# Layer-norm row statistics moved one segment earlier, with two rows in the first one-hot segment

A Trainium2 kernel in raw Bass, reviewed for correctness before it was run.

## The reference

~~~python
import numpy as np
import jax
import jax.numpy as jnp
def _softmax(x, axis=-1):
    return jax.nn.softmax(x, axis=axis)
def _gelu(x):
    return jax.nn.gelu(x, approximate=True)
def _silu(x):
    return jax.nn.silu(x)
def _sigmoid(x):
    return jax.nn.sigmoid(x)
def _layernorm(x, axis=-1, eps=1e-05):
    m = jnp.mean(x, axis=axis, keepdims=True)
    v = jnp.var(x, axis=axis, keepdims=True)
    return (x - m) / jnp.sqrt(v + eps)
def _scatter_add(tgt, idx, src, axis=0):
    return tgt.at[idx].add(src)
def _segment_sum(src, seg, n):
    return jax.ops.segment_sum(src, seg, n)
kernel_name = 'mk_gps_d1_gnn_r32_6d92fe'
def setup_inputs(seed: int=0):
    np.random.seed(seed)
    _w = jnp.asarray
    def _rec_inputs():
        import jax
        import jax.numpy as jnp
        _gk = jax.random.key(seed)
        x = -0.0003019 + 1 * jax.random.normal(jax.random.fold_in(_gk, 1), (625, 1024), jnp.float32)
        src = jax.random.randint(jax.random.fold_in(_gk, 2), (10000,), 0, 625, jnp.int32)
        dst = jax.random.randint(jax.random.fold_in(_gk, 3), (10000,), 0, 625, jnp.int32)
        _o = jnp.argsort(dst, stable=True)
        src = src[_o]
        dst = dst[_o]
        return (x, src, dst)
    x, src, dst = _rec_inputs()
    def _L0_gnn_setup():
        import jax, jax.numpy as jnp
        import numpy as np
        N, IN_FEAT, OUT_FEAT, HEADS, E = (625, 1024, 256, 4, 10000)
        NEG_SLOPE = 0.2
        key = jax.random.key(seed)
        k1, k2, k3, k4, k5, k6 = jax.random.split(key, 6)
        h = jax.random.normal(k1, (N, IN_FEAT), dtype=jnp.float32)
        src = jax.random.randint(k2, (E,), 0, N, dtype=jnp.int32)
        dst = jax.random.randint(k3, (E,), 0, N, dtype=jnp.int32)
        W = jax.random.normal(k4, (HEADS, IN_FEAT, OUT_FEAT), dtype=jnp.float32) * (1.0 / np.sqrt(IN_FEAT))
        a_l = jax.random.normal(k5, (HEADS, OUT_FEAT), dtype=jnp.float32) * (1.0 / np.sqrt(OUT_FEAT))
        a_r = jax.random.normal(k6, (HEADS, OUT_FEAT), dtype=jnp.float32) * (1.0 / np.sqrt(OUT_FEAT))
        return {'h': h, 'W': W, 'a_l': a_l, 'a_r': a_r, 'src': src, 'dst': dst}
    _L0_gnn_all = _L0_gnn_setup()
    _L0_gnn_in = {k: v for k, v in _L0_gnn_all.items() if k in ('W', 'a_l', 'a_r')}
    del _L0_gnn_all
    def _L0_mix_setup():
        import jax, jax.numpy as jnp
        import numpy as np
        B, S, D_MODEL, N_HEADS = (4, 256, 1024, 16)
        D_K = D_MODEL // N_HEADS
        key = jax.random.key(seed)
        k1, k2, k3 = jax.random.split(key, 3)
        x = jax.random.normal(k1, (B, S, D_MODEL), dtype=jnp.float32)
        w_qkv = jax.random.normal(k2, (D_MODEL, 3 * D_MODEL), dtype=jnp.float32) * (1.0 / np.sqrt(D_MODEL))
        w_o = jax.random.normal(k3, (D_MODEL, D_MODEL), dtype=jnp.float32) * (1.0 / np.sqrt(D_MODEL))
        return {'x': x, 'w_qkv': w_qkv, 'w_o': w_o}
    _L0_mix_all = _L0_mix_setup()
    _L0_mix_in = {k: v for k, v in _L0_mix_all.items() if k in ('w_qkv', 'w_o')}
    del _L0_mix_all
    def _L0_ffn_setup():
        import jax, jax.numpy as jnp
        import numpy as np
        IN_FEATURES = 1024
        OUT_FEATURES = 1024
        B, S = (8, 128)
        key = jax.random.key(seed)
        kx, kw = jax.random.split(key)
        x = jax.random.normal(kx, (B, S, IN_FEATURES), dtype=jnp.float32)
        weight = jax.random.normal(kw, (OUT_FEATURES, IN_FEATURES), dtype=jnp.float32) * 0.1
        bias = jnp.zeros((OUT_FEATURES,), dtype=jnp.float32)
        return {'x': x, 'weight': weight, 'bias': bias}
    _L0_ffn_all = _L0_ffn_setup()
    _L0_ffn_in = {k: v for k, v in _L0_ffn_all.items() if k in ('weight', 'bias')}
    del _L0_ffn_all
    return {'x': x, 'src': src, 'dst': dst, 'L0_gnn_W': _L0_gnn_in['W'], 'L0_gnn_a_l': _L0_gnn_in['a_l'], 'L0_gnn_a_r': _L0_gnn_in['a_r'], 'L0_mix_w_qkv': _L0_mix_in['w_qkv'], 'L0_mix_w_o': _L0_mix_in['w_o'], 'L0_ffn_weight': _L0_ffn_in['weight'], 'L0_ffn_bias': _L0_ffn_in['bias']}
def reference(x, src, dst, L0_gnn_W, L0_gnn_a_l, L0_gnn_a_r, L0_mix_w_qkv, L0_mix_w_o, L0_ffn_weight, L0_ffn_bias):
    import jax
    import jax.numpy as jnp
    def _L0_gnn_ref(h, W, a_l, a_r, src, dst):
        import jax, jax.numpy as jnp
        import numpy as np
        N, IN_FEAT, OUT_FEAT, HEADS, E = (625, 1024, 256, 4, 10000)
        NEG_SLOPE = 0.2
        z = jnp.einsum('ni,hif->nhf', h, W)
        el = jnp.einsum('nhf,hf->nh', z, a_l)
        er = jnp.einsum('nhf,hf->nh', z, a_r)
        e = jax.nn.leaky_relu(el[src] + er[dst], NEG_SLOPE)
        m = jax.ops.segment_max(e, dst, num_segments=N)
        ex = jnp.exp(e - m[dst])
        s = jax.ops.segment_sum(ex, dst, num_segments=N)
        alpha = ex / s[dst]
        out = jax.ops.segment_sum(alpha[:, :, None] * z[src], dst, num_segments=N)
        return out.reshape(N, HEADS * OUT_FEAT)
    def _L0_mix_ref(x, w_qkv, w_o):
        import jax, jax.numpy as jnp
        import numpy as np
        B, S, D_MODEL, N_HEADS = (4, 256, 1024, 16)
        D_K = D_MODEL // N_HEADS
        b, s, dm = x.shape
        h, d = (N_HEADS, D_K)
        qkv = (x @ w_qkv).reshape(b, s, 3, h, d)
        q, k, v = (qkv[:, :, 0], qkv[:, :, 1], qkv[:, :, 2])
        q = jax.nn.elu(q) + 1.0
        k = jax.nn.elu(k) + 1.0
        kv = jnp.einsum('bnhd,bnhf->bhdf', k, v)
        k_sum = k.sum(axis=1)
        numerator = jnp.einsum('bnhd,bhdf->bnhf', q, kv)
        denominator = jnp.einsum('bnhd,bhd->bnh', q, k_sum)[..., None] + 1e-06
        attn = (numerator / denominator).reshape(b, s, dm)
        return attn @ w_o
    def _L0_ffn_ref(x, weight, bias):
        import jax, jax.numpy as jnp
        import numpy as np
        IN_FEATURES = 1024
        OUT_FEATURES = 1024
        B, S = (8, 128)
        w_scale = jnp.mean(jnp.abs(weight))
        q_weight = jnp.sign(weight) * (jnp.abs(weight) > 0.5 * w_scale).astype(weight.dtype)
        i_scale = jnp.max(jnp.abs(x)) / 127.0
        q_input = jnp.clip(jnp.round(x / i_scale), -128.0, 127.0)
        out = jnp.einsum('bsk,ok->bso', q_input, q_weight) * w_scale * i_scale
        out = out + bias
        return out
    xn = _layernorm(x, axis=-1)
    x = x + _L0_gnn_ref(xn, L0_gnn_W, L0_gnn_a_l, L0_gnn_a_r, src, dst) + _L0_mix_ref(xn[None], L0_mix_w_qkv, L0_mix_w_o)[0]
    x = x + _L0_ffn_ref(_layernorm(x, axis=-1)[None], L0_ffn_weight, L0_ffn_bias)[0]
    return x
_drawn_inputs = setup_inputs
def setup_inputs(seed=0):
    import zlib
    import numpy as np
    out = dict(_drawn_inputs(seed))
    spreads = {'L0_ffn_bias': (0.0, 0.1)}
    factors = {}
    for name, (base, spread) in spreads.items():
        noise = np.random.default_rng([zlib.crc32(name.encode()), seed]).standard_normal(out[name].shape)
        drawn = base * np.exp(spread * noise) if base else spread * noise
        out[name] = jnp.asarray(drawn.astype(out[name].dtype))
    for name, factor in factors.items():
        out[name] = (out[name] * factor).astype(out[name].dtype)
    return out
~~~

## The kernel before

This version passed the check below.

Parts that the change does not touch are left out, as marked.

~~~python
import concourse.bass as bass
from concourse import mybir
from contextlib import ExitStack
def gps_layer(nc, x, edges, a_lr, weights, ffn_weights, bias, out):
    f32, f32r, bf16 = mybir.dt.float32, mybir.dt.float32r, mybir.dt.bfloat16
    f16, i16, i32, fp8 = mybir.dt.float16, mybir.dt.int16, mybir.dt.int32, mybir.dt.float8e4
    ALU, ACT = mybir.AluOpType, mybir.ActivationFunctionType
    AX = mybir.AxisListType
    ds = bass.ds
    N, D = x.shape
    P = 125
    NT = N // P
    KT = D // 128
    HEADS, F = 4, 256
    CH = 512
    DK, PAIR = 64, 128
    NPAIR = D // PAIR
    HP = NPAIR // 2
    E = edges.shape[1]
    ET = E // P
    SEG = ET // NT
    RING = SEG // 2
    STATS_AT = [0, 1, 2, 3, 6, 7, 8, 9, 10]
    QUAD = 4
    HALF = (N + 1) // 2 + 1
    NPAD = 2 * ((N + 1) // 2)
    BASE = 4096
    GROUP_SEGS = [(0, 1), (2, 3), (4,)]
    NG = len(GROUP_SEGS)
    assert max(len(g) for g in GROUP_SEGS) * SEG * P < BASE and NT * P == N and ET * P == E
    MAGIC = 12582912.0
    NEG = -1.0e38
    NEG_FLOOR = -4.0e37
    SLOPE, LN_EPS, DEN_EPS = 0.2, 1e-5, 1e-6
    Z_CH, KV_CH, Q_CH = 2, 4, 2
    RQ = (Z_CH + KV_CH) * KT
    UPS = 2 * NT
    NU = D // CH * KT
    ctx = ExitStack()
    with ctx:
        base = (nc.sbuf_base + 31) // 32 * 32
        AREA = 60480
        RAW, WHI, WLO = 126016, 134208, 142400
        KVO, CNT, MSK, ELB, GAT = 150592, 154752, 161024, 167296, 172320
        PHI, TERN, TMP, FRAW, IOTA, END = 174752, 184992, 193184, 203424, 207520, 208800
        ctx.enter_context(nc.sbuf_tensor("arena", [128, END], mybir.dt.uint8))
        def at(name, shape, dtype, offset):
            return nc.alloc_sbuf_tensor_at(name, shape, dtype, offset=base + offset)
        def sb(name, shape, dtype=f32):
            return ctx.enter_context(nc.sbuf_tensor(name, shape, dtype))
        x_sb = at("x_sb", [P, NT, D], f32, 0)
        act_hi = at("act_hi", [128, KT, N], f32r, 20480)
        act_lo = at("act_lo", [128, KT, N], f32r, 40480)
        z_hi = at("z_hi", [P, NT, D], f32r, AREA)
        z_lo = at("z_lo", [P, NT, D], f32r, AREA + 20480)
        k_sb = at("k_sb", [P, NT, CH], f32, AREA + 40960)
        v_sb = at("v_sb", [P, NT, HP, PAIR + 1], f32, AREA + 51200)
        onehot_dst = at("onehot_dst", [P, RING, NPAD], bf16, AREA)
        onehot_src = at("onehot_src", [P, RING, HALF], bf16, AREA + 20032)
        csum = at("csum", [P, NT, HALF], f32, AREA + 32768)
        row_t_sb = at("row_t_sb", [128, 2, 4, P], f32, AREA + 40960)
        alr = at("alr", [P, 2, D], f32, AREA + 48512)
        edge_i = at("edge_i", [P, 2, ET], i32, AREA + 56704)
        half_i = at("half_i", [P, 2, ET], i32, AREA + 57344)
        dst_f = at("dst_f", [P, ET], f32, AREA + 57984)
        src_half = at("src_half", [P, ET], f32, AREA + 58304)
        src_worth = at("src_worth", [P, ET], f32, AREA + 58624)
        wo_hi = at("wo_hi", [128, KT, D], f32r, AREA)
        wo_lo = at("wo_lo", [128, KT, D], f32r, AREA + 32768)
        w_raw = at("w_raw", [128, QUAD, CH], f32, RAW)
        w_hi = at("w_hi", [128, QUAD, CH], f32r, WHI)
        w_lo = at("w_lo", [128, QUAD, CH], f32r, WLO)
        tern = at("tern", [128, KT, D], fp8, TERN)
        kv_blocks = at("kv_blocks", [128, NPAIR, PAIR + 2], f32, KVO)
        counts = at("counts", [P, NT, NPAD], i16, CNT)
        no_edge = at("no_edge", [P, NT, NPAD], bf16, MSK)
        el_rows = at("el_rows", [P, 2, N], f32, ELB)
        q_t = at("q_t", [128, NPAIR, N], f32, CNT)
        packed = at("packed", [P, NG, NT, HALF], f32, GAT)
        score = at("score", [P, 2, N], f32, GAT)
        exp_a = at("exp_a", [P, N], f32, GAT + 5024)
        exp_b = at("exp_b", [P, N], f32, GAT + 7552)
        prob = at("prob", [P, 2, N], f32, GAT + 10080)
        pt_hi = at("pt_hi", [P, NT, P], f32r, GAT + 15104)
        pt_lo = at("pt_lo", [P, NT, P], f32r, GAT + 17632)
        diag = at("diag", [P, 2, NT, P], f32, GAT + 10080)
        junk = at("junk", [P, F], f32, GAT)
        centred = at("centred", [P, NT, D], f32, RAW)
        phi_q = at("phi_q", [P, NT, CH], f32, PHI)
        f_raw = at("f_raw", [128, 2, CH], f32, FRAW)
        above = at("above", [128, 2, CH], fp8, IOTA)
        bias_sb = at("bias_sb", [P, D], f32, PHI)
        quant_t = at("quant_t", [128, 2, KT, 128], bf16, PHI + 4096)
        tmp = at("tmp", [P, NT, CH], f32, TMP)
        unpack = at("unpack", [P, NT, HALF], f32, TMP)
        rows = at("rows", [P, 2, D], f32, TMP)
        iota = at("iota", [P, NPAD], f16, IOTA)
        ident = sb("ident", [128, 128])
# ... lines 99 to 109 left out
        gmax = sb("gmax", [1, 1])
        abs_sum = sb("abs_sum", [128, NU + 1])
        scales = sb("scales", [128, 8])
        ps = ctx.enter_context(nc.psum_tensor("ps", [128, 8, 512], f32))
        pt_ps = ps[:, 5:7, :].rearrange("p b (c q) -> p (b c) q", q=128)
        AGG = 7
        def sem(name):
            return ctx.enter_context(nc.semaphore(name))
        edges_in, alr_in, bias_in = sem("edges_in"), sem("alr_in"), sem("bias_in")
        row_t_in = sem("row_t_in")
        x_in = [sem(f"x_in{t}") for t in range(NT)]
        raw_in = [sem(f"raw_in{s}") for s in range(QUAD)]
        f_in = [sem(f"f_in{s}") for s in range(2)]
# ... lines 123 to 127 left out
        bank_free = sem("bank_free")
        ln_a, ln_std = sem("ln_a"), sem("ln_std")
        row_mid, row_ready, row_t = sem("row_mid"), sem("row_ready"), sem("row_t")
        act_ready = sem("act_ready")
# ... lines 132 to 156 left out
        LNS = 10
        ELS = 4
        EL0 = 1 + Z_CH * NT * ELS
        QT_STEP = 2 * KT - NT
        TERN_FIRST = 6
        NUNIT = HEADS * NT
        UNIT_STEPS = [5, 6, 7, 9, 10, 11, 12, 13, 14, 15]
        EL_STEP = 3
        def unit(u):
            return u // NT, u % NT
        def stream_q(i):
            return RQ + i if i < QUAD else RQ + QUAD + 2 * (i - QUAD) + 1
        def stream_o(i):
            return RQ + QUAD + 2 * i if i < NU - QUAD else RQ + NU + i
        NSTREAM = RQ + 2 * NU
        EARLY = RQ + QUAD
        block = ctx.enter_context(nc.Block())
        @block.sync
        def _(sp):
            sp.dma_start(edge_i[:], edges.rearrange("a (p t) -> p a t", p=P)).then_inc(edges_in, 16)
            for t in range(NT):
                sp.dma_start(x_sb[:, t, :], x[t * P:(t + 1) * P, :]).then_inc(x_in[t], 16)
            for s in range(QUAD):
                sp.dma_start(w_raw[:, s, :], weights[s]).then_inc(raw_in[s], 16)
# ... lines 181 to 186 left out
            for s in range(2):
                sp.dma_start(f_raw[:, s, :], ffn_weights[s]).then_inc(f_in[s], 16)
            with sp.Fori(1, NU // 2) as h:
                for s in range(2):
                    sp.wait_ge(f_abs, h * 2 + (s - 1))
                    sp.dma_start(f_raw[:, s, :], ffn_weights[ds(h * 2 + s, 1)].rearrange("a p n -> p (a n)"))\
                      .then_inc(f_in[s], 16)
            for s in range(2):
                sp.wait_ge(f_abs, NU + s - 1)
                sp.dma_start(f_raw[:, s, :], ffn_weights[s]).then_inc(f_in[s], 16)
            QA = EARLY // QUAD + 1
            with sp.Fori(1, QA) as q:
                load_quad(q)
            with sp.Fori(QA, NSTREAM // QUAD) as q:
                load_quad(q)
                for s in range(2):
                    u = (q - QA) * 2 + (s + 2)
                    sp.wait_ge(f_tern, u - 1)
                    sp.dma_start(f_raw[:, s, :], ffn_weights[ds(u, 1)].rearrange("a p n -> p (a n)"))\
                      .then_inc(f_in[s], 16)
            for u in range(2 + 2 * (NSTREAM // QUAD - QA), NU):
                sp.wait_ge(f_tern, u - 1)
                sp.dma_start(f_raw[:, u % 2, :], ffn_weights[u]).then_inc(f_in[u % 2], 16)
# ... lines 210 to 218 left out
        def _(pool):
            pool.iota(iota[:], [[1, NPAD]], base=0, channel_multiplier=0,
                      allow_small_or_imprecise_dtypes=True).then_inc(consts, 1)
            pool.memset(zeros[:], 0.0).then_inc(consts, 1)
            pool.memset(ones[:], 1.0).then_inc(consts, 1)
            pool.memset(ident[:], 0.0).then_inc(consts, 1)
            pool.wait_ge(consts, 4)
            pool.affine_select(out=ident[:], in_=ident[:], compare_op=ALU.not_equal, fill=1.0, base=0,
                               pattern=[[-1, 128]], channel_multiplier=1).then_inc(consts, 1)
            pool.memset(kv_blocks[:], 0.0).then_inc(kv_zero, 1)
            def lo_quad(q):
                for s in range(QUAD):
                    pool.wait_ge(w_hi_ready, q * QUAD + (s + 1))
                    pool.tensor_tensor(w_lo[:, s, :], w_raw[:, s, :], w_hi[:, s, :].bitcast(f32),
                                       ALU.subtract).then_inc(w_ready, 1)
            lo_quad(0)
            for t in range(NT):
                for b in range(2):
                    pool.wait_ge(row_t_in, 2 * t + b + 1)
                    sl = (slice(None), slice(4 * b, 4 * b + 4), slice(t * P, (t + 1) * P))
                    pool.tensor_tensor(act_lo[sl], row_t_sb[:, b, :, :], act_hi[sl].bitcast(f32),
                                       ALU.subtract).then_inc(act_ready, 1)
            with pool.Fori(1, EARLY // QUAD) as q:
                lo_quad(q)
            def lo_q(i):
                pool.wait_ge(w_hi_ready, stream_q(i) + 1)
                pool.tensor_tensor(w_lo[:, i % QUAD, :], w_raw[:, stream_q(i) % QUAD, :],
                                   w_hi[:, i % QUAD, :].bitcast(f32), ALU.subtract).then_inc(w_ready, 1)
            def lo_o(i):
                c, k = i // KT, i % KT
                pool.wait_ge(w_hi_ready, stream_o(i) + 1)
                pool.tensor_tensor(wo_lo[:, k, c * CH:(c + 1) * CH], w_raw[:, stream_o(i) % QUAD, :],
                                   wo_hi[:, k, c * CH:(c + 1) * CH].bitcast(f32),
                                   ALU.subtract).then_inc(w_ready, 1)
            for i in range(NU):
                lo_o(i)
                if i + QUAD < NU:
                    lo_q(i + QUAD)
            pool.wait_ge(bias_in, 16)
            for t in range(NT):
                pool.wait_ge(centred_in, t + 1)
                pool.tensor_tensor(x_sb[:, t, :], x_sb[:, t, :], bias_sb[:], ALU.add).then_inc(biased, 1)
        @block.scalar
        def _(act):
            def hi_unit(slot):
                act.activation(w_hi[:, slot, :], w_raw[:, slot, :], ACT.Copy).then_inc(w_hi_ready, 1)
            def row(t):
                act.wait_ge(ln_a, LNS * t + 5)
                act.activation(ln[:, t, 1:2], ln[:, t, 0:1], ACT.Sqrt).then_inc(ln_std, 1)
                if t >= 2:
                    act.wait_ge(row_t, 2 * (t - 1))
                act.activation(rows[:, t % 2, :], x_sb[:, t, :], ACT.Identity, bias=ln[:, t, 7:8]).then_inc(row_mid, 1)
                act.wait_ge(row_mid, t + 1)
                act.wait_ge(ln_a, LNS * (t + 1))
                act.activation(rows[:, t % 2, :], rows[:, t % 2, :], ACT.Identity, scale=ln[:, t, 6:7])\
                   .then_inc(row_ready, 1)
            def split_rows(t):
                for b in range(2):
                    src = pt_ps[:, 4 * b:4 * b + 4, :P]
                    act.wait_ge(row_t, 2 * t + b + 1)
                    act.activation(act_hi[:, 4 * b:4 * b + 4, t * P:(t + 1) * P], src, ACT.Copy)
                    if t >= 1:
                        act.wait_ge(act_ready, 2 * (t - 1) + b + 1)
                    act.activation(row_t_sb[:, b, :, :], src, ACT.Copy).then_inc(row_t_in, 1)
            def copy_counts(g):
                for nt in range(NT):
                    act.wait_ge(count_done, g * NT + nt + 1)
                    act.activation(packed[:, g, nt, :], ps[:P, nt, :HALF], ACT.Copy).then_inc(bank_free, 1)
            def abs_of(pair):
                for u in (2 * pair, 2 * pair + 1):
                    act.wait_ge(f_in[u % 2], 16 * (u // 2 + 1))
                    act.activation(f_raw[:, u % 2, :], f_raw[:, u % 2, :], ACT.Abs,
                                   accum_out=abs_sum[:, u:u + 1]).then_inc(f_abs, 1)
            row(0)
            for s in range(QUAD):
                act.wait_ge(raw_in[s], 16)
                hi_unit(s)
            abs_of(0)
            for t in range(NT):
                split_rows(t)
                if t + 1 < NT:
                    abs_of(t * 2 + 1)
                    row(t + 1)
                    if t < NT - 2:
                        abs_of(t * 2 + 2)
                if t in (0, 2):
                    copy_counts(t // 2)
            copy_counts(2)
            def step_split(ci, k, q):
                s = k % QUAD
                act.wait_ge(raw_in[s], q * 16 + 16)
                if k < KT - 1:
                    act.wait_ge(w_used, ci * (KT - 1) + (k + 1))
                else:
                    act.wait_ge(proj_done, ci * NT + NT)
                hi_unit(s)
            with act.Fori(0, Z_CH) as c:
                for k in range(KT - 1):
                    step_split(c, k, c * 2 + (k // QUAD + 1))
                for nt in range(NT):
                    act.wait_ge(proj_done, c * NT + (nt + 1))
                    act.wait_ge(z_used, c * NT + (nt + 1))
                    act.activation(tmp[:, nt, :], ps[:P, nt, :], ACT.Copy).then_inc(bank_free, 1)
                step_split(c, KT - 1, c * 2 + 2)
                for nt in range(NT):
                    act.wait_ge(bank_free, (c + NG) * NT + (nt + 1))
                    act.activation(z_hi[:, nt, ds(c * CH, CH)], tmp[:, nt, :], ACT.Copy).then_inc(z_hi_ready, 1)
            def phi(dst, ci, round_, between=None):
                def exp(nt):
                    act.wait_ge(kq_min, round_ * NT + (nt + 1))
                    act.activation(dst[:, nt, :], dst[:, nt, :], ACT.Exp).then_inc(kq_exp, 1)
                for nt in range(NT):
                    act.wait_ge(proj_done, ci * NT + (nt + 1))
                    act.wait_ge(kq_ready, round_ * NT + (nt + 1))
                    act.activation(tmp[:, nt, :], ps[:P, nt, :], ACT.Copy).then_inc(bank_free, 1)
                    if nt >= 1:
                        exp(nt - 1)
                if between:
                    between()
                exp(NT - 1)
            def exps_of(u, un):
                b = u % 2
                act.wait_ge(st, un * 6 + 6)
                act.wait_ge(pr, un * 2 + 1)
                act.activation(exp_a[:], score[:, b, :], ACT.Exp, bias=sm[:, u, 2:3]).then_inc(exps, 1)
                act.activation(exp_b[:], score[:, b, :], ACT.Exp, bias=sm[:, u, 3:4], scale=SLOPE).then_inc(exps, 1)
            with act.Fori(0, 2) as j:
                for g in range(2 * KT):
                    if g == EL_STEP + 1:
                        for a in range(2):
                            act.wait_ge(el_ps, j * 2 + (a + 1))
                            act.activation(el_rows[:, a, :].rearrange("p (c q) -> p c q", q=P),
                                           pt_ps[:P, 0:NT, :P], ACT.Copy).then_inc(el_free, 1)
                        exps_of(0, j * UPS)
                    if g in UNIT_STEPS:
                        u = UNIT_STEPS.index(g)
                        act.wait_ge(pt_done, j * UPS + (u + 1))
                        act.wait_ge(agg_done, j * UPS + (u + 1))
                        act.activation(pt_hi[:], pt_ps[:P, 0:NT, :P], ACT.Copy).then_inc(pt_hi_ready, 1)
                        if u + 1 < UPS:
                            exps_of(u + 1, j * UPS + (u + 1))
                    def split():
                        ci = j * 2 + (Z_CH + g // KT)
                        step_split(ci, g % KT, ci * 2 + (g % KT // QUAD + 1))
                    if g == KT - 1:
                        phi(k_sb, j * 2 + Z_CH, j, split)
                    elif g == 2 * KT - 1:
                        for nt in range(NT):
                            act.wait_ge(proj_done, (j * 2 + (Z_CH + 1)) * NT + (nt + 1))
                            act.wait_ge(ones_v, 1)
                            act.wait_ge(kv_done, j * 2 + 1)
                            act.activation(v_sb[:, nt, :, 0:PAIR],
                                           ps[:P, nt, :].rearrange("p (r f) -> p r f", f=PAIR),
                                           ACT.Copy).then_inc(bank_free, 1)
                        split()
                    else:
                        split()
            def hi_at(dst, pos):
                act.wait_ge(raw_in[pos % QUAD], 16 * (pos // QUAD + 1))
                act.activation(dst, w_raw[:, pos % QUAD, :], ACT.Copy).then_inc(w_hi_ready, 1)
            def hi_q(i):
                ci, k = Z_CH + KV_CH + i // KT, i % KT
                if i + QUAD < NU:
                    if k < KT - 1:
                        act.wait_ge(w_used, ci * (KT - 1) + k + 1)
                    else:
                        act.wait_ge(proj_done, ci * NT + NT)
                    hi_at(w_hi[:, i % QUAD, :], stream_q(i + QUAD))
            def copy_q_t(i):
                c, t = i // NT, i % NT
                act.wait_ge(qt_done, i + 1)
                act.activation(q_t[:, HP * c:HP * c + HP, t * P:(t + 1) * P],
                               pt_ps[:, 4 * (i % 2):4 * (i % 2) + 4, :P], ACT.Copy).then_inc(qt_free, 1)
            act.wait_ge(agg_done, NUNIT + 1)
            act.wait_ge(kv_done, 2 * 2 + 1)
            for i in range(NU):
                ci = Z_CH + KV_CH + i // KT
                hi_at(wo_hi[:, i % KT, i // KT * CH:(i // KT + 1) * CH], stream_o(i))
                if i % KT == KT - 1:
                    phi(phi_q, ci, 2 + i // KT, lambda: hi_q(i))
                else:
                    hi_q(i)
                if i >= QT_STEP:
                    copy_q_t(i - QT_STEP)
            for i in range(NT, 2 * NT):
                copy_q_t(i)
            def second_ln(t):
                act.wait_ge(x1, X1S * t + 7)
                act.activation(centred[:, t, :], x_sb[:, t, :], ACT.Identity, bias=ln[:, t, 7:8]).then_inc(centred_in, 1)
                act.activation(ln[:, t, 1:2], ln[:, t, 0:1], ACT.Sqrt).then_inc(ln_std, 1)
            for t in range(NT):
                for b in range(2):
                    act.wait_ge(attn_t, 2 * t + b + 1)
                    act.activation(act_hi[:, 4 * b:4 * b + 4, t * P:(t + 1) * P],
                                   ps[:, 4 + b, :].rearrange("p (c q) -> p c q", q=128)[:, :, :P],
                                   ACT.Copy).then_inc(attn_hi, 1)
                if t >= 1:
                    second_ln(t - 1)
            second_ln(NT - 1)
            for t in range(NT):
                for b in range(2):
                    act.wait_ge(quant_ps, 2 * t + b + 1)
                    if t >= 2:
                        act.wait_ge(ffn_done, 2 * (t - 1))
                    act.activation(quant_t[:, t % 2, 4 * b:4 * b + 4, :P],
                                   ps[:, 6 + b, :].rearrange("p (c q) -> p c q", q=128)[:, :, :P],
                                   ACT.Copy, bias=-MAGIC).then_inc(quant_ready, 1)
        @block.vector
        def _(dve):
            def rstd_step(i, c, signal, n):
                if i > 0:
                    dve.wait_ge(signal, n + i)
                if i == 0:
                    dve.reciprocal(c[:, 2:3], c[:, 1:2]).then_inc(signal, 1)
                elif i == 1:
                    dve.tensor_tensor(c[:, 3:4], c[:, 2:3], c[:, 2:3], ALU.mult).then_inc(signal, 1)
                elif i == 2:
                    dve.tensor_tensor(c[:, 4:5], c[:, 3:4], c[:, 0:1], ALU.mult).then_inc(signal, 1)
                elif i == 3:
                    dve.tensor_scalar(c[:, 5:6], c[:, 4:5], -0.5, 1.5, ALU.mult, ALU.add).then_inc(signal, 1)
                else:
                    dve.tensor_tensor(c[:, 6:7], c[:, 5:6], c[:, 2:3], ALU.mult).then_inc(signal, 1)
            dve.wait_ge(edges_in, 16)
            dve.tensor_copy(dst_f[:], edge_i[:, 1, :]).then_inc(idx, 1)
            dve.tensor_scalar(half_i[:, 0, :], edge_i[:, 0, :], 1, None, ALU.arith_shift_right).then_inc(idx, 1)
            dve.tensor_scalar(half_i[:, 1, :], edge_i[:, 0, :], 1, None, ALU.bitwise_and).then_inc(idx, 1)
            dve.wait_ge(idx, 3)
            dve.tensor_copy(src_half[:], half_i[:, 0, :]).then_inc(idx, 1)
            dve.tensor_scalar(src_worth[:], half_i[:, 1, :], float(BASE - 1), 1.0, ALU.mult, ALU.add).then_inc(idx, 1)
            dve.wait_ge(idx, 5)
            dve.wait_ge(consts, 5)
            def onehots(n, s):
                dve.wait_ge(oh_used, n * SEG + (s + 1))
                dve.tensor_scalar(onehot_dst[:, s % RING, :], iota[:], dst_f[:, ds(n * SEG + s, 1)], None,
                                  ALU.is_equal).then_inc(oh_ready, 1)
                dve.tensor_scalar(onehot_src[:, s % RING, :], iota[:, :HALF], src_half[:, ds(n * SEG + s, 1)],
                                  src_worth[:, ds(n * SEG + s, 1)], ALU.is_equal, ALU.mult).then_inc(oh_ready, 1)
            def statistics(n, step):
                row = x_sb[:, ds(n, 1), :].rearrange("p a d -> p (a d)")
                c = ln[:, ds(n, 1), :].rearrange("p a d -> p (a d)")
                if step < 2:
                    dve.bn_stats(bn[:, step, :], row[:, step * CH:(step + 1) * CH]).then_inc(ln_a, 1)
                elif step == 2:
                    dve.bn_aggr(mv[:], bn[:].rearrange("p a b -> p (a b)")).then_inc(ln_a, 1)
                elif step == 3:
                    dve.wait_ge(ln_a, n * LNS + 3)
                    dve.tensor_scalar(c[:, 0:1], mv[:, 1:2], LN_EPS, None, ALU.add).then_inc(ln_a, 1)
                    dve.tensor_scalar(c[:, 7:8], mv[:, 0:1], -1.0, None, ALU.mult).then_inc(ln_a, 1)
                else:
                    if step == 4:
                        dve.wait_ge(ln_std, n + 1)
                    rstd_step(step - 4, c, ln_a, n * LNS + 5)
            def segment(n, arrived):
                for s in range(SEG):
                    if s == STATS_AT[2]:
                        dve.wait_ge(ln_a, n * LNS + 2)
                    onehots(n, s)
                    if s in STATS_AT:
                        if s == STATS_AT[0]:
                            for t in arrived:
                                dve.wait_ge(x_in[t], 16)
                        statistics(n, STATS_AT.index(s))
            segment(0, [0])
            with dve.Fori(1, NT) as n:
                segment(n, range(1, NT))
            dve.wait_ge(f_abs, NU)
            dve.reduce_sum(abs_sum[:, NU:NU + 1], abs_sum[:, :NU], axis=AX.X).then_inc(fscale, 1)
            dve.wait_ge(row_t, 2 * NT)
            ups = 0
            dve.wait_ge(bank_free, NG * NT)
            for g in range(NG):
                pk, un, cs = packed[:, g, :, :], unpack[:], csum[:]
                dve.tensor_scalar(un, pk, -BASE / 2.0 + 48.0, 1.0 / BASE, ALU.add, ALU.mult).then_inc(up, 1)
                ups += 1
                dve.wait_ge(up, ups)
                dve.tensor_scalar(un, un, MAGIC, MAGIC, ALU.add, ALU.subtract).then_inc(up, 1)
                ups += 1
                dve.wait_ge(up, ups)
                dve.scalar_tensor_tensor(pk, un, -float(BASE), pk, ALU.mult, ALU.add).then_inc(up, 1)
                if g == 0:
                    dve.tensor_copy(cs, un).then_inc(up, 1)
                elif g < NG - 1:
                    dve.tensor_tensor(cs, cs, un, ALU.add).then_inc(up, 1)
                else:
                    dve.tensor_tensor(counts[:, :, 1:NPAD:2], cs[:, :, :NPAD // 2], un[:, :, :NPAD // 2],
                                      ALU.add).then_inc(up, 1)
                ups += 2
                dve.wait_ge(up, ups)
            for g in range(1, NG - 1):
                dve.tensor_tensor(packed[:, 0, :, :], packed[:, 0, :, :], packed[:, g, :, :], ALU.add).then_inc(up, 1)
                ups += 1
                dve.wait_ge(up, ups)
            dve.tensor_tensor(counts[:, :, 0:NPAD:2], packed[:, 0, :, :NPAD // 2],
                              packed[:, NG - 1, :, :NPAD // 2], ALU.add).then_inc(up, 1)
            ups += 1
            dve.wait_ge(up, ups)
            dve.tensor_scalar(no_edge[:], counts[:], 0.0, NEG, ALU.is_equal, ALU.mult).then_inc(up, 1)
            ups += 1
            dve.wait_ge(up, ups)
            dve.sem_inc(z_used, NT)
            dve.wait_ge(alr_in, 16)
            dve.sem_inc(el, 1)
            with dve.Fori(0, Z_CH) as c:
                for nt in range(NT):
                    for a in range(2):
                        for side in range(2):
                            if a == 0 and side == 0:
                                dve.wait_ge(bank_free, (c + NG) * NT + (nt + 1))
                            dve.wait_ge(el, (c * NT + nt) * ELS + (2 * a + side + 1))
                            dve.scalar_tensor_tensor(
                                out=junk[:], in0=tmp[:, nt, a * F:(a + 1) * F], scalar=1.0,
                                in1=alr[:, side, ds(c * CH + a * F, F)], op0=ALU.mult, op1=ALU.mult,
                                accum_out=elr[:, nt, ds(c * 2 + (side * HEADS + a), 1)]).then_inc(el, 1)
                    dve.wait_ge(el, (c * NT + nt) * ELS + (ELS + 1))
                    dve.wait_ge(z_hi_ready, c * NT + (nt + 1))
                    dve.tensor_tensor(z_lo[:, nt, ds(c * CH, CH)], tmp[:, nt, :],
                                      z_hi[:, nt, ds(c * CH, CH)].bitcast(f32), ALU.subtract).then_inc(z_used, 1)
            dve.wait_ge(z_used, (1 + Z_CH) * NT)
            dve.wait_ge(fs_ps, 1)
            dve.tensor_scalar(scales[:, 0:1], ps[:, 7, 0:1], 1.0 / (D * D), None, ALU.mult).then_inc(fscale, 1)
            dve.wait_ge(fscale, 2)
            dve.tensor_scalar(scales[:, 1:2], scales[:, 0:1], 0.5, None, ALU.mult).then_inc(fscale, 1)
            dve.tensor_scalar(scales[:, 2:3], scales[:, 0:1], -0.5, None, ALU.mult).then_inc(fscale, 1)
            dve.wait_ge(fscale, 4)
            dve.sem_inc(kq_ready, NT)
            dve.memset(v_sb[:, :, :, PAIR:PAIR + 1], 1.0).then_inc(ones_v, 1)
            dve.sem_inc(pr, 1)
            def phi(dst, round_, ci):
                def end(nt):
                    dve.wait_ge(kq_exp, round_ * NT + (nt + 1))
                    dve.scalar_tensor_tensor(dst[:, nt, :], tmp[:, nt, :], 1.0, dst[:, nt, :],
                                             ALU.add, ALU.max).then_inc(kq_ready, 1)
                for nt in range(NT):
                    dve.wait_ge(bank_free, (ci + NG) * NT + (nt + 1))
                    dve.tensor_scalar(dst[:, nt, :], tmp[:, nt, :], 0.0, None, ALU.min).then_inc(kq_min, 1)
                    if nt >= 1:
                        end(nt - 1)
                end(NT - 1)
            def scores(u, j):
                a, dt = unit(u)
# ... lines 559 to 589 left out
            def add_gat(u, j):
# ... lines 591 to 598 left out
                dve.scalar_tensor_tensor(x_sb[:, dt, cols], ps[:P, AGG, :F], rsum[:, u:u + 1],
                                         x_sb[:, dt, cols], ALU.mult, ALU.add).then_inc(agg_free, 1)
            with dve.Fori(0, 2) as j:
                for a in range(2):
                    for s in range(NT):
# ... lines 604 to 629 left out
            def ternary(u):
                b, c, k = u % 2, u // KT, u % KT
                dve.wait_ge(f_in[b], 16 * ((NU + u) // 2 + 1))
                if u >= 2:
                    dve.wait_ge(f_tern, u - 1)
# ... lines 635 to 642 left out
            phi(phi_q, 2, Z_CH + KV_CH)
            for u in range(TERN_FIRST, NU):
                ternary(u)
            phi(phi_q, 3, Z_CH + KV_CH + 1)
            PB = [3, 3, 2]
# ... lines 648 to 734 left out
        def _(pe):
# ... lines 736 to 748 left out
            def count(half, end):
                with pe.Fori(half, end) as q:
                    for s in range(RING):
                        pe.wait_ge(oh_ready, q * (2 * RING) + (2 * s + 2))
# ... lines 753 to 758 left out
            for g, segs in enumerate(GROUP_SEGS):
# ... lines 760 to 763 left out
                for n in segs:
                    if n >= 1:
                        row_transposes(n - 1)
                    if n < NT - 1:
                        count(2 * n, 2 * n + 2)
                    else:
                        count(2 * n, 2 * n + 1)
                        row_transposes(n)
# ... lines 772 to 776 left out
            pe.wait_ge(act_ready, 2 * NT)
            def step(ci, k, unit_no, slot):
                pe.wait_ge(w_ready, unit_no)
                for nt in range(NT):
# ... lines 781 to 787 left out
                if k < KT - 1:
                    last.then_inc(w_used, 1)
            with pe.Fori(0, Z_CH) as c:
                for k in range(KT):
                    step(c, k, c * KT + (k + 1), k % QUAD)
            pe.wait_ge(fscale, 1)
            pe.matmul(ps[:, 7, 0:1], ones[:], abs_sum[:, NU:NU + 1], start=True, stop=True).then_inc(fs_ps, 1)
            pe.sem_inc(kv_done, 1)
            pe.sem_inc(agg_done, 1)
            pe.sem_inc(agg_free, 1)
            pe.sem_inc(kv_free, 1)
            with pe.Fori(0, 2) as j:
                for g in range(2 * KT):
                    u = UNIT_STEPS.index(g) if g in UNIT_STEPS else None
                    if u is not None:
                        a, dt = unit(u)
# ... lines 804 to 808 left out
                    ci = j * 2 + (Z_CH + g // KT)
                    step(ci, g % KT, ci * KT + (g % KT + 1), g % QUAD)
                    if g == EL_STEP:
                        for a in range(2):
                            pe.wait_ge(el, j * (2 * NT) + (EL0 + a * NT + NT))
                            if a == 1:
                                pe.wait_ge(el_free, j * 2 + 1)
                            else:
                                pe.wait_ge(kv_free, j * 8 + 1)
                            for s in range(NT):
# ... lines 819 to 838 left out
            def q_transposes(i):
# ... lines 840 to 845 left out
                last.then_inc(qt_done, 1)
            for i in range(NU):
                if i == QT_STEP:
                    pe.wait_ge(kv_free, 2 * 8 + 1)
                if i >= QT_STEP:
                    q_transposes(i - QT_STEP)
                step(Z_CH + KV_CH + i // KT, i % KT, stream_q(i) + 1, i % QUAD)
            for i in range(NT, 2 * NT):
                q_transposes(i)
# ... lines 855 to 902 left out
            quant_transposes(0)
            pe.wait_ge(f_tern, NU)
            for t in range(NT):
                if t + 1 < NT:
# ... lines 907 to 918 left out
def _lay_out(src, dst, W, a_l, a_r, w_qkv, w_o, weight):
    import numpy as np
    heads, d, f = W.shape
    z = _units(W.transpose(1, 0, 2).reshape(d, heads * f))
# ... lines 923 to 938 left out
def kernel(x, src, dst, L0_gnn_W, L0_gnn_a_l, L0_gnn_a_r, L0_mix_w_qkv, L0_mix_w_o, L0_ffn_weight, L0_ffn_bias):
    import numpy as np
    import concourse.bacc as bacc
    from concourse.bass_utils import run_bass_kernel_spmd
    arrays = {"x": np.asarray(x)}
# ... lines 944 to 948 left out
    args = [nc.dram_tensor(k, v.shape, mybir.dt.from_np(v.dtype), kind="ExternalInput").ap()
            for k, v in arrays.items()]
    out = nc.dram_tensor("out_0", x.shape, mybir.dt.float32, kind="ExternalOutput").ap()
# ... lines 952 to 955 left out
~~~

## The change

The change brings the first layer norm forward by one row relative to the edge-counting loop, so that ScalarE can normalise a row before TensorE is ready to transpose it. The first one-hot segment on VectorE carries the statistics of rows 0 and 1. Segments 1 to 3 carry rows 2 to 4 and the last segment carries none. ScalarE runs `row(1)` before its first transposed split and then stays two rows ahead, and the absolute-value passes over the FFN weights are placed around the new order.

~~~diff
--- before.py
+++ after.py
@@ -19,9 +19,9 @@
     E = edges.shape[1]
     ET = E // P
     SEG = ET // NT
     RING = SEG // 2
-    STATS_AT = [0, 1, 2, 3, 6, 7, 8, 9, 10]
+    STATS_AT = [0, 1, 2, 3, 5, 6, 7, 8, 9]
     QUAD = 4
     HALF = (N + 1) // 2 + 1
     NPAD = 2 * ((N + 1) // 2)
     BASE = 4096
@@ -292,16 +292,18 @@
             row(0)
             for s in range(QUAD):
                 act.wait_ge(raw_in[s], 16)
                 hi_unit(s)
+            row(1)
             abs_of(0)
             for t in range(NT):
                 split_rows(t)
-                if t + 1 < NT:
+                if t + 2 < NT:
                     abs_of(t * 2 + 1)
-                    row(t + 1)
-                    if t < NT - 2:
-                        abs_of(t * 2 + 2)
+                    row(t + 2)
+                    abs_of(t * 2 + 2)
+                elif t + 2 == NT:
+                    abs_of(NU // 2 - 1)
                 if t in (0, 2):
                     copy_counts(t // 2)
             copy_counts(2)
             def step_split(ci, k, q):
@@ -456,8 +458,11 @@
             def statistics(n, step):
                 row = x_sb[:, ds(n, 1), :].rearrange("p a d -> p (a d)")
                 c = ln[:, ds(n, 1), :].rearrange("p a d -> p (a d)")
                 if step < 2:
+                    if step == 0:
+                        for a in ([n] if isinstance(n, int) else range(2, NT)):
+                            dve.wait_ge(x_in[a], 16)
                     dve.bn_stats(bn[:, step, :], row[:, step * CH:(step + 1) * CH]).then_inc(ln_a, 1)
                 elif step == 2:
                     dve.bn_aggr(mv[:], bn[:].rearrange("p a b -> p (a b)")).then_inc(ln_a, 1)
                 elif step == 3:
@@ -467,21 +472,21 @@
                 else:
                     if step == 4:
                         dve.wait_ge(ln_std, n + 1)
                     rstd_step(step - 4, c, ln_a, n * LNS + 5)
-            def segment(n, arrived):
+            def segment(n, rows_at):
                 for s in range(SEG):
-                    if s == STATS_AT[2]:
-                        dve.wait_ge(ln_a, n * LNS + 2)
+                    steps = [(t, STATS_AT.index(s - at_)) for t, at_ in rows_at if s - at_ in STATS_AT]
+                    for t, step in steps:
+                        if step == 2:
+                            dve.wait_ge(ln_a, t * LNS + 2)
                     onehots(n, s)
-                    if s in STATS_AT:
-                        if s == STATS_AT[0]:
-                            for t in arrived:
-                                dve.wait_ge(x_in[t], 16)
-                        statistics(n, STATS_AT.index(s))
-            segment(0, [0])
-            with dve.Fori(1, NT) as n:
-                segment(n, range(1, NT))
+                    for t, step in steps:
+                        statistics(t, step)
+            segment(0, [(0, 0), (1, 7)])
+            with dve.Fori(1, NT - 1) as n:
+                segment(n, [(n + 1, 2)])
+            segment(NT - 1, [])
             dve.wait_ge(f_abs, NU)
             dve.reduce_sum(abs_sum[:, NU:NU + 1], abs_sum[:, :NU], axis=AX.X).then_inc(fscale, 1)
             dve.wait_ge(row_t, 2 * NT)
             ups = 0
~~~

## The check

The check is the build for the chip, then a run in the instruction-level simulator with its race detector on. The run must end, and the outputs must be finite and agree with the reference within bounds. The ways it can end:

A. it passes
B. a data race: two accesses to the same memory (SBUF, PSUM or DRAM) that nothing orders, a PSUM bank conflict among them
C. a semaphore race: a wait that different increments can meet, or an increment or clear that is not ordered with a wait and can change what the wait sees
D. deadlock or hang: instructions wait on each other for ever, whether the build finds the cycle, the simulator stops, or the run times out
E. NaN or inf turns up in an output or on the way
F. wrong values: finite, but they differ from the reference by more than the check allows
G. a read of memory that was never written or still holds another tile's data, or an access out of bounds
H. the build refuses the kernel: no space, an operand or instruction that the hardware rules do not allow, or a check of the builder such as low-precision accumulation
I. the chip stops the program with an error

## The review, before the run

**Sizes.** E = 10000 and P = 125, so ET = 80, SEG = 16, RING = 8 and NT = 5. One row of statistics raises `ln_a` by LNS = 10. The steps give 1, 1, 1, 2 and then five single increments.

**`ln_a` in segment 0 (least trusted).** The call is `segment(0, [(0, 0), (1, 7)])` with `STATS_AT = [0, 1, 2, 3, 5, 6, 7, 8, 9]`. Both rows raise the same semaphore, and every threshold still has the form `t * LNS + k`. That form assumes row t's increments begin only after all ten of row t-1. They now interleave:

- s = 0 to 3: row 0 steps 0 to 3 bring `ln_a` to 5.
- s = 5, 6: row 0 steps 4 and 5 bring it to 7.
- s = 7: row 0 step 6 makes 8, then row 1's first `bn_stats` makes 9.
- s = 8: row 0 step 7 makes 10, then row 1's second `bn_stats` makes 11.
- s = 9: the pairs are (0, 8) and (1, 2). Because row 1 is at step 2, `dve.wait_ge(ln_a, t * LNS + 2)` asks for 12 before `onehots(n, s)`.

The twelfth increment is row 0 step 8, which VectorE issues after that wait at the same s. No other visible code raises `ln_a`, so VectorE waits on itself with the count at 11.

Everything else then stops. ScalarE stands in `row(1)` at `act.wait_ge(ln_a, LNS * t + 5)`, which needs 15. TensorE's `count` loop gets no one-hots from s = 9 on. GpSimd waits for transposed rows.

**Row 1's last step is lost.** Row 1 at offset 7 needs s = 7 + 9 = 16, but `range(SEG)` ends at 15. The final multiply into `ln[:, 1, 6:7]` is never emitted. Without the first stall, segment 0 would end at 19. Row 2's wait for 22 would then find 21, so VectorE would stop again.

**ScalarE's scale for row 0.** `act.wait_ge(ln_a, LNS * (t + 1))` asks for 10. The tenth increment is now `c[:, 5:6]` at s = 8, not the write of `c[:, 6:7]`. ScalarE therefore passes while VectorE is stuck and reads `ln[:, 0, 6:7]`, which nothing has written. If the simulator lets that read through with NaN there, row 0 of `rows` becomes NaN. A stop on intermediate NaN or on an unwritten read would be reported before the stall. Otherwise the run ends in the stall, because this row is never transposed and no output is stored. A data-race report is less likely, since the conflicting VectorE write never executes.

**Checked and safe.**

- Same-engine order within row 0: the `rstd_step` waits for 6, 7 and 8 still cover their producers, for example 8 for `c[:, 4:5]`.
- `bn` and `mv`: row 0's readers are complete by the wait on 6, before row 1 overwrites `bn` at s = 7.
- `x_in`: `statistics` step 0 waits on its own row for a Python int and on rows 2 to 4 inside the loop.
- Rows 2 to 4 at offset 2 end at s = 11, inside the segment.
- `abs_of`: pairs 0, then 1 to 6 in t = 0 to 2, then 7 at t = 3. All eight pairs are still covered in order.
- `rows` double buffer: `row(2)` waits for `row_t` ≥ 2, which `split_rows(0)` has already required.
- `copy_counts(0)` follows `row(2)`, whose square root segment 1 needs, so there is no cycle there.
- Index expressions such as `ds(n + 1, 1)` have the affine form used elsewhere, so a build refusal is unlikely.
- Shapes, dtypes, PSUM banks and numerics are unchanged.

**Chances.** A 1%, B 8%, C 3%, D 57%, E 16%, F 1%, G 12%, H 1%, I 1%.

Forecast: D.

## The result

The version read memory that it had not written, or went out of bounds.

~~~text
RuntimeError: Attempt to read data for sbuf tensor ln (id: 59) accessed memory that's uninitialized
~~~

## The repair

A later version passed the same check. Against the failing version:

~~~diff
--- before.py
+++ after.py
@@ -14,19 +14,19 @@
     HEADS, F = 4, 256
     CH = 512
     DK, PAIR = 64, 128
     NPAIR = D // PAIR
     HP = NPAIR // 2
     E = edges.shape[1]
     ET = E // P
     SEG = ET // NT
     RING = SEG // 2
-    STATS_AT = [0, 1, 2, 3, 5, 6, 7, 8, 9]
+    STATS_AT = [0, 1, 2, 3, 5, 6, 6, 7, 7]
     QUAD = 4
     HALF = (N + 1) // 2 + 1
     NPAD = 2 * ((N + 1) // 2)
     BASE = 4096
     GROUP_SEGS = [(0, 1), (2, 3), (4,)]
     NG = len(GROUP_SEGS)
     assert max(len(g) for g in GROUP_SEGS) * SEG * P < BASE and NT * P == N and ET * P == E
     MAGIC = 12582912.0
     NEG = -1.0e38
@@ -469,26 +469,26 @@
                     dve.wait_ge(ln_a, n * LNS + 3)
                     dve.tensor_scalar(c[:, 0:1], mv[:, 1:2], LN_EPS, None, ALU.add).then_inc(ln_a, 1)
                     dve.tensor_scalar(c[:, 7:8], mv[:, 0:1], -1.0, None, ALU.mult).then_inc(ln_a, 1)
                 else:
                     if step == 4:
                         dve.wait_ge(ln_std, n + 1)
                     rstd_step(step - 4, c, ln_a, n * LNS + 5)
             def segment(n, rows_at):
                 for s in range(SEG):
-                    steps = [(t, STATS_AT.index(s - at_)) for t, at_ in rows_at if s - at_ in STATS_AT]
+                    steps = [(t, i) for t, first in rows_at for i, at_ in enumerate(STATS_AT) if first + at_ == s]
                     for t, step in steps:
                         if step == 2:
                             dve.wait_ge(ln_a, t * LNS + 2)
                     onehots(n, s)
                     for t, step in steps:
                         statistics(t, step)
-            segment(0, [(0, 0), (1, 7)])
+            segment(0, [(0, 0), (1, 8)])
             with dve.Fori(1, NT - 1) as n:
                 segment(n, [(n + 1, 2)])
             segment(NT - 1, [])
             dve.wait_ge(f_abs, NU)
             dve.reduce_sum(abs_sum[:, NU:NU + 1], abs_sum[:, :NU], axis=AX.X).then_inc(fscale, 1)
             dve.wait_ge(row_t, 2 * NT)
             ups = 0
             dve.wait_ge(bank_free, NG * NT)
             for g in range(NG):
~~~

## Which parts matter

Each of these was run through the same check:

- only the part of the repair at lines 23 to 23 (from `STATS_AT = [0, 1, 2, 3, 5, 6, 7, 8, 9]`) of the failing version: deadlocked ("DeadlockException: Deadlock detected! / simulate(): machine quiescent with 39 timeline(s) still parked — deadlock: /   core 0 I-1325: parked on SemWait { wait: SyncWait { sync_type: semaphore, id: 122, ant_name: Some("ln_a"), wait_mode: sem_ge_imm, wait_value: Some(8), wait_reg: None }, receive_overhead_ns: 7 }")
- only the part of the repair at lines 478 to 478 (from `steps = [(t, STATS_AT.index(s - at_)) for t, at_ in rows_at if s - at_`) of the failing version: read memory that it had not written, or went out of bounds, as before
- only the part of the repair at lines 485 to 485 (from `segment(0, [(0, 0), (1, 7)])`) of the failing version: failed with a data race ("RaceCondition: Single-core race (core 0) / READ(ln) without proper synchronization with prior op WRITE(ln) which is DVE instruction #36, but this READ is only synchronized with DVE instructions through #33. / Prior Instruction I-1337 : DVE TensorTensor wait:S[ln_a]>=9 out=[dt.float32@ln_set+6:[[45, 125], [1, 1]]] in=[dt.float32@ln_set+5:[[45, 125], [1, 1]], dt.float32@ln_set+2:[[45, 125], [1, 1]]] op=AluOpType.mult  update:S[ln_a]++1")
- the repair without its part at lines 23 to 23 (from `STATS_AT = [0, 1, 2, 3, 5, 6, 7, 8, 9]`) of the failing version: failed with a data race ("RaceCondition: Single-core race (core 0) / READ(ln) without proper synchronization with prior op WRITE(ln) which is DVE instruction #36, but this READ is only synchronized with DVE instructions through #33. / Prior Instruction I-1337 : DVE TensorTensor wait:S[ln_a]>=9 out=[dt.float32@ln_set+6:[[45, 125], [1, 1]]] in=[dt.float32@ln_set+5:[[45, 125], [1, 1]], dt.float32@ln_set+2:[[45, 125], [1, 1]]] op=AluOpType.mult  update:S[ln_a]++1")
- the repair without its part at lines 478 to 478 (from `steps = [(t, STATS_AT.index(s - at_)) for t, at_ in rows_at if s - at_`) of the failing version: deadlocked ("DeadlockException: Deadlock detected! / simulate(): machine quiescent with 41 timeline(s) still parked — deadlock: /   core 0 I-1325: parked on SemWait { wait: SyncWait { sync_type: semaphore, id: 122, ant_name: Some("ln_a"), wait_mode: sem_ge_imm, wait_value: Some(8), wait_reg: None }, receive_overhead_ns: 7 }")
- the repair without its part at lines 485 to 485 (from `segment(0, [(0, 0), (1, 7)])`) of the failing version: passed the check

## Why

The fault lies in `segment(0, [(0, 0), (1, 7)])` together with `STATS_AT = [0, 1, 2, 3, 5, 6, 7, 8, 9]`. Rows 0 and 1 raise the same semaphore `ln_a`, and every wait on it has the form `t * LNS + k`. That form holds for all of these waits only if all ten increments of row 0 come before the first of row 1, as they did with one row per segment.

**Count in segment 0.**
- s = 0 to 3: row 0 steps 0 to 3 bring `ln_a` to 5.
- s = 5 and 6: steps 4 and 5 make 7.
- s = 7: row 0 step 6 makes 8, and row 1's first `bn_stats` makes 9.
- s = 8: row 0 step 7, the write of `c[:, 5:6]`, makes 10. Row 1's second `bn_stats` makes 11.
- s = 9: VectorE comes first to `dve.wait_ge(ln_a, t * LNS + 2)` with t = 1, which asks for 12. Row 0 step 8, the only write of `ln[:, 0, 6:7]` in this first layer norm, stands later in the same trip.

ScalarE in `row(0)` waits at `act.wait_ge(ln_a, LNS * (t + 1))`, which is 10. That wait is met by the tenth increment, before step 8 has run. ScalarE then reads `scale=ln[:, t, 6:7]`, and the tool stops on uninitialised memory in `ln`. The message names no column. The other columns of row 0 that ScalarE reads in `row(0)`, 0 and 7, were written by the count of 5.

Had the read been let through, VectorE would wait for 12 at a count of 11, with the next increment behind its own wait. Row 1's last step, at s = 7 + 9 = 16, also lies outside `range(SEG)`. The run shown reports neither.

**What the repair does.** The new `STATS_AT = [0, 1, 2, 3, 5, 6, 6, 7, 7]` ends row 0 at s = 7 with exactly 10. It needs the `enumerate` form at line 478. `STATS_AT.index` returns only the first place of a repeated value, so steps 6 and 8 would vanish.

The runs of parts agree:
- Line 23 alone deadlocks at `wait_value: Some(8)`. After step 5 the count is 7, step 6 is not emitted, and step 7 waits for 8.
- Line 23 with line 485 deadlocks in the same way.
- Line 478 alone changes nothing, because the old offsets are all distinct.
- Line 485 alone, or with 478, gives the data race. With row 1 starting at 8, row 1's first `bn_stats` is now the tenth increment. Counting the five index instructions as #1 to #5, it is #33. The two one-hots at s = 9 are #34 and #35, and the late write of column 6 is #36. This is the same early release of ScalarE, but now the write does take place.
- Lines 23 and 478 without 485 pass.

So lines 23 and 478 together cure the fault; they do not merely silence the check. They put row 0's write of column 6 before any increment by row 1, so 10 again means that row 0 is complete. They also bring row 1's last step inside the segment.

Moving row 1 from 7 to 8 is not needed. At s = 7 the list order already emits row 0's two last steps before row 1's first. The new `row(1)` placement, the `abs_of` order and the `x_in` waits have nothing to do with the fault, since the repair leaves them as they were.

That VectorE would stall in the failing version is arithmetic on the visible lines. The run shown ended with the read error and reported no stall.

## On a chip

It would do harm on a chip too. By the code, ScalarE would scale row 0 with whatever bytes lie in `ln[:, 0, 6:7]`, and VectorE would then wait for 12 at a count of 11 for ever; the Trainium skill's page "Debugging Trainium Hangs" lists unsatisfiable semaphore waits among the causes of a hang. No chip run is shown.

## The review in hindsight

The review named the cause and chose another letter. It counted `ln_a` correctly to 11. It saw that the tenth increment was the write of `c[:, 5:6]`, and wrote that ScalarE "reads `ln[:, 0, 6:7]`, which nothing has written". It even noted that a stop on an unwritten read "would be reported before the stall".

The step that went wrong is the weighting after that: "Otherwise the run ends in the stall". It was assumed, without anything to support it, that the read would most likely be let through, so D got 57% and G 12%.

The order was settled by the code. When VectorE parks at 11, ScalarE's wait for 10 is already met and ScalarE can still move. A deadlock can be declared only once nothing moves, so the faulty read must execute first. A run ends at the first error that the tool raises, and by the order of the code the earliest illegal act was that read. Whether the tool stops with an error on it or carries on with NaN is a property of the tool that the code alone does not show.

The finding that the racing write never executes was also right. The race appears only in the part runs in which row 1 starts at 8 with the old `STATS_AT`.

## What to carry to other kernels

When two iterations that share one counting semaphore are overlapped, recount every threshold of the form `t * LNS + k`: it is valid only if the first `t * LNS + k` increments are all those of earlier iterations and the first k of iteration t. Check the waits of other engines as well, because a borrowed increment can release a reader before its data is written. When a schedule list gains repeated entries, look for `index` and `in` lookups that silently drop steps. If a trace shows both a bad read and a later stall, the read comes first when its own wait is already met.
